# A change to a kernel

A Trainium2 kernel in raw Bass. Each change is traced through the code before it is run; then its result is given, and at the end why.

## The kernel

This version passes the check below. Parts that the changes do not touch are left out, as marked.

~~~python
from contextlib import ExitStack
import concourse.bass as bass
from concourse import mybir
ALU = mybir.AluOpType
ACT = mybir.ActivationFunctionType
AX = mybir.AxisListType
F32 = mybir.dt.float32
I32 = mybir.dt.int32
P = 128
NODES, DIM = 12500, 256
NB = -(-NODES // P)
CHUNK = 4
NCH = -(-NB // CHUNK)
ROWS = NCH * CHUNK * P
LAST = NB - (NCH - 1) * CHUNK
KC = DIM // P
# ... lines 17 to 28 left out
LOT = 4
HELD = 21
SPAN = 32
PLACED = 58
EARLY = 20
class Ctx:
# ... lines 35 to 45 left out
    def sb(self, name, shape, dt=F32):
        return self.stack.enter_context(self.nc.sbuf_tensor(f"{self.stage}_{name}", list(shape), dt))
    def ps(self, name, shape, dt=F32):
        return self.stack.enter_context(self.nc.psum_tensor(f"{self.stage}_{name}", list(shape), dt))
    def sem(self, name):
        self.sems.append(self.nc.alloc_semaphore(f"{self.stage}_{name}"))
        return self.sems[-1]
class Link:
    def __init__(self, eng, sem, base=0):
        self.eng, self.sem, self.base, self.n = eng, sem, base, 0
# ... lines 56 to 63 left out
    K = {
        "ident": c.sb("ident", [P, P]), "ones": c.sb("ones", [P, P]),
        "iota": c.sb("iota", [P, P]), "iotai": c.sb("iotai", [P, P], I32),
        "low": c.sb("low", [P, 1]), "eps": c.sb("eps", [P, 1]), "bneps": c.sb("bneps", [P, 1]),
    }
# ... lines 69 to 86 left out
def sort_keys(nc, K, name, src, dst, keys, tag, own, tables):
    M = keys[0].shape[1]
    LB, PB = M.bit_length() - 1, P.bit_length() - 1
    E = src.shape[0]
    full = E // P
    rest = E - full * P
# ... lines 93 to 228 left out
class FirstTables:
    SLOTS, LOT, STORES = 7, 8, 4
    def __init__(self, nc, K, name, xin, ws, table, copies):
        self.nc, self.K, self.name, self.ws, self.copies = nc, K, name, ws, copies
        self.xv, self.tv = (t.rearrange("(b p) d -> p b d", p=P) for t in (xin, table))
# ... lines 234 to 237 left out
    def place(self, c):
        L, C = self.LOT, self.ws.shape[2]
        self.x = [c.sb(f"x{s}", [P, 2, DIM]) for s in range(2 * L)]
        self.xn = [c.sb(f"xn{s}", [P, 2, DIM]) for s in range(L)]
        self.xT = [c.sb(f"xT{h}", [P, KC, 2, P]) for h in range(2)]
        self.rows = [c.sb(f"rows{s}", [P, 2, C]) for s in range(self.STORES)]
        self.stats = c.sb("stats", [P, 2 * L, 6])
        self.mv, self.sd, self.rstd, self.off = ([c.sb(f"{n}{h}", [P, 2 * L, w]) for h in range(2)]
                                                 for n, w in (("mv", 2), ("sd", 1), ("rstd", 1), ("off", 1)))
        self.xTp = [c.ps(f"xTp{h}", [P, KC, 2, P]) for h in range(2)]
        self.hp = [c.ps(f"hp{j}", [P, 512]) for j in range(2)]
        self.x_in = [c.sem(f"x_in{s}") for s in range(2 * L)]
        self.stored = [c.sem(f"stored{s}") for s in range(self.STORES)]
# ... lines 251 to 268 left out
    def count(self, dve, slot, half):
        nc, mv = self.nc, self.mv[slot % 2]
# ... lines 271 to 362 left out
class RouterOrder:
    SLOTS, LOCAL, SEP, PIECES, BURST = 6, 4, 32, 7, 7
    def __init__(self, nc, K, c, name, words, src, dst, sorted_keys, seps, firsts, start, count):
        self.nc, self.K, self.src, self.dst, self.start, self.count = nc, K, src, dst, start, count
        self.sorted_keys, self.seps, self.firsts = sorted_keys, seps, firsts
        self.words = sorted_keys.rearrange("(w o) -> w o", o=1)
        E = src.shape[0]
# ... lines 370 to 372 left out
        SEP = self.SEP
# ... lines 374 to 384 left out
        self.below, self.at = c.sb(f"{name}below", [P, NB]), c.sb(f"{name}at", [P, NB])
# ... lines 386 to 439 left out
    def vector(self, dve, banks):
        nc, K, keys, M = self.nc, self.K, self.keys, self.M
        tt, ts = nc.vector.tensor_tensor, nc.vector.tensor_scalar
        link = Link(dve, self.made)
# ... lines 444 to 468 left out
        link.n = 2
# ... lines 470 to 536 left out
        below, at, SEP = self.below, self.at, self.SEP
# ... lines 538 to 582 left out
class EdgeSums:
    G, LAG = 46, 3
    def __init__(self, nc, K, c, cols, H, F, table, sorted_keys, start, count, nodes, made, fill, starti, rsum, endi, has):
        self.nc, self.K, self.cols, self.H, self.table = nc, K, cols, H, table
        self.nodes, self.made = nodes, made
        self.fill, self.rsum, self.sorted_keys, self.start, self.count = fill, rsum, sorted_keys, start, count
        self.W, self.D, self.X = H + F, F // H, 2 * H + F
        self.endi, self.has, self.starti = endi, has, starti
# ... lines 591 to 624 left out
    def split_keys(self, dve):
        nc, cols, has, first, tmpn = self.nc, self.cols, self.has, self.first, self.tmpn
        dst, dstf, inner, before = self.dst, self.dstf, self.lone, self.run
        link = Link(dve, self.ready)
        ts, tt, copy = nc.vector.tensor_scalar, nc.vector.tensor_tensor, nc.vector.tensor_copy
# ... lines 630 to 650 left out
        link(nc.vector.scalar_tensor_tensor(out=tmpn[:, :], in0=self.start[:, :], scalar=-1.0,
                                            in1=self.count[:, :], op0=ALU.add, op1=ALU.add))
# ... lines 653 to 698 left out
        nc, H, W, X = self.nc, self.H, self.W, self.X
        tt, ts, scan = nc.vector.tensor_tensor, nc.vector.tensor_scalar, nc.vector.tensor_tensor_scan
        link = Link(dve, self.piece, g * (self.HIGHS + self.SUMS))
# ... lines 702 to 714 left out
        link(nc.vector.scalar_tensor_tensor(out=score, in0=score, scalar=SLOPE, in1=score, op0=ALU.mult, op1=ALU.max))
# ... lines 716 to 727 left out
        nc, H, W, D = self.nc, self.H, self.W, self.D
        link = Link(dve, self.piece, g * (self.HIGHS + self.SUMS) + self.HIGHS)
# ... lines 730 to 744 left out
        nc, K, H, W, D, X, NG = self.nc, self.K, self.H, self.W, self.D, self.X, self.NG
# ... lines 746 to 753 left out
            met, join = c.sb("met", [P, X]), c.sb("join", [P, 3, W])
# ... lines 755 to 832 left out
def edge_layout(nc, K, name, keys, cols, lay, lasts, arena, table, slot, room, landed):
    KB = cols // P
    assert keys.shape[1] == cols and KB % 4 == 0
    with Ctx(nc, name) as c:
        parts, at = [], 0
# ... lines 838 to 850 left out
        before = c.sb("before", [P, 1])
# ... lines 852 to 866 left out
        here, there, after = nodef[:, 1:cols + 1], nodef[:, 0:cols], nodef[:, 2:cols + 2]
        with nc.Block() as block:
# ... lines 869 to 934 left out
            def _(dve):
                link = Link(dve, ch)
                tt, ts, stt = nc.vector.tensor_tensor, nc.vector.tensor_scalar, nc.vector.scalar_tensor_tensor
# ... lines 938 to 1004 left out
def sum_messages(nc, K, name, tiles, H, table, lay, sums, room, beside, landed, begun=0):
    W, R, D, G, T = DIM + H, DIM + 2 * H, DIM // H, H // 4, SPAN
# ... lines 1007 to 1011 left out
    HELD = 4
    assert tiles % T == 0 and N % 2 == 1 and H % 4 == 0 and T % BANKS == 0 and LOTS % RING == 0 and LOTS % HELD == 0
    with Ctx(nc, name) as c:
# ... lines 1015 to 1024 left out
        to = [c.sb(f"to{q}", [P, LOT, P]) for q in range(RING)]
# ... lines 1026 to 1046 left out
        with nc.Block() as block:
            @block.sync
            def _(sp):
                def load_src(a, k):
                    sp.dma_start(src[a][:, :], lay["srcs"][:, bass.ds(k * T, T)]).then_inc(src_in[a], 16)
                def load_meta(a, k):
                    sp.dma_start(side[a][:, :, :], lay["side"][:, bass.ds(k * T, T), :]).then_inc(meta_in[a], 16)
# ... lines 1054 to 1090 left out
            def _(pool):
                def gather(a, u):
                    nc.gpsimd.indirect_dma_start(
                        slot[a][:, u, :], None, table,
                        bass.IndirectOffsetOnAxis(ap=src[a][:, u:u + 1], axis=0)).then_inc(landed[a], 16)
                def again(i, r):
                    pool.wait_ge(src_in[r], i * 16 + 32)
                    for q in range(LOTS):
                        pool.wait_ge(summed, i * (2 * T) + r * T + (q + 1) * LOT + RING * LOT)
                        pool.sem_inc(passed, 1)
                        for u in range(LOT):
                            gather(r, q * LOT + u)
                for a in range(2):
                    pool.wait_ge(src_in[a], 16)
                    pool.sem_inc(passed, 1)
# ... lines 1106 to 1112 left out
            def _(act):
                def rows_to(a, k, q, turn):
# ... lines 1115 to 1117 left out
                    for u in range(LOT):
                        ab = nc.scalar.activation(to[s][:, u, :], K["iota"][:, :], ACT.Abs,
                                                  bias=mark[a][:, q * LOT + u:q * LOT + u + 1])
# ... lines 1121 to 1219 left out
            def _(dve):
                tt, stt, ts = nc.vector.tensor_tensor, nc.vector.scalar_tensor_tensor, nc.vector.tensor_scalar
# ... lines 1222 to 1399 left out
class Sums:
    def __init__(self, nc, c, sums, lasts, acc):
        self.nc, self.rows, self.lasts, self.acc = nc, sums.rearrange("r (u w) -> (r u) w", u=LOT), lasts, acc
        self.arrived = [c.sem(f"sums_arrived{s}") for s in range(2)]
        self.ready = c.sem("sums_ready")
# ... lines 1405 to 1421 left out
def begin(nc, c, x, xp, arena, fill, layers):
    extra = ROWS - NODES
    copied = c.sem("x_copied")
# ... lines 1425 to 1429 left out
    with Ctx(nc, "begin") as s:
        loaded, ch = s.sem("loaded"), s.sem("ch")
        work = []
        for w, att_src, att_dst, ws, at in layers:
            F = w.shape[1]
# ... lines 1435 to 1438 left out
        with nc.Block() as block:
            @block.sync
            def _(sp):
                for w, att_src, att_dst, ws, at, F, att, prod in work:
                    sp.dma_start(ws[:, :, at:at + F], w.rearrange("(k p) f -> p k f", p=P)).then_inc(loaded, 16)
# ... lines 1444 to 1466 left out
def node_tables(nc, K, name, xin, ws, table, bias):
    N, XS, HS = NB // 2, 4, 4
    assert NB % 2 == 0
    C, TW = ws.shape[2], table.shape[1]
    with Ctx(nc, name) as c:
        x = [c.sb(f"x{s}", [P, 2, DIM]) for s in range(XS)]
        xn = [c.sb(f"xn{h}", [P, 2, DIM]) for h in range(2)]
# ... lines 1474 to 1477 left out
        stats = [c.sb(f"stats{h}", [P, 2, 6]) for h in range(2)]
        mv = [c.sb(f"mv{h}", [P, 2, 2]) for h in range(2)]
        sd = [c.sb(f"sd{h}", [P, 2, 1]) for h in range(2)]
        rstd = [c.sb(f"rstd{h}", [P, 2, 1]) for h in range(2)]
        xTp = [c.ps(f"xTp{h}", [P, KC, 2, P]) for h in range(2)]
        hp = [[c.ps(f"hp{h}{j}", [P, 512]) for j in range(2)] for h in range(2)]
        (var_ready, sd_ready, scaled, off_ready, xn_ready, xT_ready, xT_copied, h_ready, h_copied, counted, more_in,
         blank) = (
            c.sem(n) for n in ("var_ready", "sd_ready", "scaled", "off_ready", "xn_ready", "xT_ready", "xT_copied",
                               "h_ready", "h_copied", "counted", "more_in", "blank"))
        x_in = [c.sem(f"x_in{s}") for s in range(XS)]
        stored = [c.sem(f"stored{s}") for s in range(HS)]
        xv = xin.rearrange("(b p) d -> p b d", p=P)
        tv = table.rearrange("(b p) d -> p b d", p=P)
        with nc.Block() as block:
            @block.sync
            def _(sp):
                for n in range(N):
                    if n >= XS:
                        sp.wait_ge(xn_ready, n - XS + 1)
                    sp.dma_start(x[n % XS][:, :, :], xv[:, 2 * n:2 * n + 2, :]).then_inc(x_in[n % XS], 16)
                    if n == 0:
                        sp.dma_start(more[:, 0:DIM], bias.partition_broadcast(P)).then_inc(more_in, 16)
            @block.vector
            def _(dve):
                def spread(n):
# ... lines 1504 to 1506 left out
                    dve.wait_ge(x_in[n % XS], 16 * (n // XS + 1))
# ... lines 1508 to 1510 left out
                def gather(n):
# ... lines 1512 to 1515 left out
                    m.then_inc(var_ready, 1)
                def scale(n):
                    h = n % 2
                    dve.wait_ge(sd_ready, n + 1)
                    if n >= 2:
                        dve.wait_ge(xn_ready, n - 1)
                    nc.vector.reciprocal(rstd[h][:, :, :], sd[h][:, :, :]).then_inc(scaled, 1)
# ... lines 1523 to 1528 left out
                def copy_h(n):
                    if n >= HS:
                        dve.wait_ge(stored[n % HS], 16 * (n // HS))
# ... lines 1532 to 1551 left out
            def _(act):
                def root(n):
                    act.wait_ge(var_ready, n + 1)
                    nc.scalar.activation(sd[n % 2][:, :, :], mv[n % 2][:, :, 1:2], ACT.Sqrt, bias=K["eps"][:, 0:1])\
                      .then_inc(sd_ready, 1)
# ... lines 1557 to 1559 left out
                def norm(n):
# ... lines 1561 to 1563 left out
                    for j in range(2):
                        m = nc.scalar.activation(xn[n % 2][:, j, :], x[n % XS][:, j, :], ACT.Identity,
                                                 bias=off[n % 2][:, j, :], scale=rstd[n % 2][:, j, :])
                    m.then_inc(xn_ready, 1)
# ... lines 1568 to 1575 left out
            def _(pe):
                def turn(n):
                    pe.wait_ge(xn_ready, n + 1)
# ... lines 1579 to 1598 left out
            def _(pool):
                for n in range(N):
                    pool.wait_ge(h_copied, n + 1)
                    pool.dma_start(tv[:, 2 * n:2 * n + 2, :], rows[n % HS][:, :, 0:TW]).then_inc(stored[n % HS], 16)
                for s in range(HS):
                    pool.wait_ge(stored[s], 16 * len(range(s, N, HS)))
def finish_and_route(nc, K, name, acc, H, xin, xout, gamma, ws, table, keep, arena, sums, start, count, fill, starti):
    D = DIM // H
    N, R, AHEAD, LATE = NB // 2, 4, 10, 8
    C, TW = ws.shape[2], table.shape[1]
# ... lines 1609 to 1611 left out
    with Ctx(nc, name) as c:
        rden = c.sb("rden", [P, NB, H])
        begins = c.sb("begins", [P, NB])
        dest = c.sem("dest")
# ... lines 1616 to 1619 left out
        room = arena[:, arena.shape[1] - 4 * R * DIM:].rearrange("p (q s j d) -> p q s j d", q=2, s=R, j=2)
        y, u = ([room[:, q, s, :, :] for s in range(R)] for q in range(2))
        at = arena.shape[1] - 4 * R * DIM - 4 * DIM
        xn = [arena[:, at + s * 2 * DIM:at + (s + 1) * 2 * DIM].rearrange("p (j d) -> p j d", j=2) for s in range(2)]
        xT = ring("xT", [P, KC, 2, P], 2)
        stats, mv, sd, rstd, off = (ring(n, [P, 2, w]) for n, w in (
# ... lines 1626 to 1630 left out
        (par_in, inverted, divided, counted, var_ready, sd_ready, scaled, off_ready, normed, gained, done,
         counted2, var2_ready, sd2_ready, scaled2, off2_ready, xn_ready, xT_ready, xT_copied, h_ready, h_copied,
         kept, placed) = (c.sem(n) for n in (
# ... lines 1634 to 1636 left out
        x_in = [c.sem(f"x_in{s}") for s in range(R)]
        stored = [c.sem(f"stored{s}") for s in range(R)]
        blocks = lambda d: d.rearrange("(b p) d -> p b d", p=P)
        xv, ov, tv = blocks(xin), blocks(xout), blocks(table)
        heads = lambda a: a.rearrange("p b (h d) -> p b h d", h=H)
        gains = par[:, :].unsqueeze(1).to_broadcast([P, 2, DIM])
        with nc.Block() as block:
            @block.sync
            def _(sp):
                def load(n):
                    sp.dma_start(x[n % R][:, :, :], xv[:, 2 * n:2 * n + 2, :]).then_inc(x_in[n % R], 16)
                sp.dma_start(par[:, :], gamma.partition_broadcast(P)).then_inc(par_in, 16)
# ... lines 1649 to 1678 left out
            def _(act):
                def root(n):
                    act.wait_ge(var_ready, n + 1)
                    nc.scalar.activation(sd[n % R][:, :, :], mv[n % R][:, :, 1:2], ACT.Sqrt,
                                         bias=K["eps"][:, 0:1]).then_inc(sd_ready, 1)
                def norm(n):
# ... lines 1685 to 1687 left out
                    for j in range(2):
                        m = nc.scalar.activation(u[n % R][:, j, :], t[n % R][:, j, :], ACT.Identity,
                                                 bias=off[n % R][:, j, :], scale=rstd[n % R][:, j, :])
                    m.then_inc(normed, 1)
                def store(n):
                    act.wait_ge(done, n + 1)
                    act.dma_start(ov[:, 2 * n:2 * n + 2, :], y[n % R][:, :, :]).then_inc(stored[n % R], 16)
                def root2(n):
                    act.wait_ge(var2_ready, n + 1)
                    nc.scalar.activation(sd2[n % R][:, :, :], mv2[n % R][:, :, 1:2], ACT.Sqrt,
                                         bias=K["eps"][:, 0:1]).then_inc(sd2_ready, 1)
                def norm2(n):
# ... lines 1700 to 1702 left out
                    for j in range(2):
                        m = nc.scalar.activation(xn[n % 2][:, j, :], y[n % R][:, j, :], ACT.Identity,
                                                 bias=off2[n % R][:, j, :], scale=rstd2[n % R][:, j, :])
                    m.then_inc(xn_ready, 1)
# ... lines 1707 to 1718 left out
                for s in range(R):
                    act.wait_ge(stored[s], 16 * len(range(s, N, R)))
            @block.tensor
            def _(pe):
                def turn(n):
                    pe.wait_ge(xn_ready, n + 1)
# ... lines 1725 to 1746 left out
            def _(dve):
                tt, stt = nc.vector.tensor_tensor, nc.vector.scalar_tensor_tensor
# ... lines 1749 to 1764 left out
                def gather(n):
# ... lines 1766 to 1768 left out
                    m.then_inc(var_ready, 1)
                def scale(n):
                    dve.wait_ge(sd_ready, n + 1)
                    nc.vector.reciprocal(rstd[n % R][:, :, :], sd[n % R][:, :, :]).then_inc(scaled, 1)
# ... lines 1773 to 1779 left out
                def finish(n):
                    dve.wait_ge(x_in[n % R], 16 * (n // R + 1))
                    if n >= R:
                        dve.wait_ge(stored[n % R], 16 * (n // R))
                        dve.wait_ge(xn_ready, n - R + 1)
# ... lines 1785 to 1815 left out
def normalise(nc, K, dve, link, x, stats, mv, sd, rstd, xn, var_ready, sd_ready, passed, count, J):
    for j in range(J):
        m = nc.vector.bn_stats(stats[:, j, :], x[:, j, :])
    link(m)
    dve.sem_inc(passed, 1)
    for j in range(J):
        m = nc.vector.bn_aggr(mv[:, j, :], stats[:, j, :])
    m.then_inc(var_ready, 1)
    dve.wait_ge(sd_ready, count)
    link(nc.vector.reciprocal(rstd[:, 0:J, :], sd[:, 0:J, :]))
    for j in range(J):
        m = nc.vector.tensor_scalar(xn[:, j, :], x[:, j, :], mv[:, j, 0:1], rstd[:, j, :], ALU.subtract, ALU.mult)
    return m
def mixing_weights(nc, c, name, arena, wr, br, w1, b1, bn1, w2, b2, bn2, wo, bo):
    NE = w1.shape[0]
    size = NE * KC * DIM
    big = [arena[:, q * size:(q + 1) * size] for q in range(3)]
    w = {"wrs": c.sb(f"{name}wrs", [P, KC, NE]), "brs": c.sb(f"{name}brs", [P, NE]), "bos": c.sb(f"{name}bos", [P, NE, DIM]),
         "par": c.sb(f"{name}par", [P, 2, 5, NE * KC]), "w_in": c.sem(f"{name}w_in"), "big_in": [c.sem(f"{name}big_in{q}") for q in range(3)],
# ... lines 1835 to 1850 left out
def mix_experts(nc, K, name, acc, H, bias, xin, xout, beta, lifted, w, order, sums):
    wrs, brs, bos, w_in = w["wrs"], w["brs"], w["bos"], w["w_in"]
    w1s, w2s, wos = w["big"]
    NE = brs.shape[1]
    par = w["par"][:, :, :, :].rearrange("p l q (e k) -> p l q e k", k=KC)
    NT = CHUNK * P
    YPC = 2 * NE
    LINKS, XLINKS, AHEAD = 6, 6, 2
    at = lambda i, J: slice(i % HELD * CHUNK, i % HELD * CHUNK + J)
    with Ctx(nc, name) as c:
        scale, shift = c.sb("scale", [P, 2, NE, KC]), c.sb("shift", [P, 2, NE, KC])
        x, xn = (c.sb(n, [P, CHUNK, DIM]) for n in ("x", "xn"))
        par_a, rden = c.sb("bias", [P, DIM]), c.sb("rden", [P, CHUNK, H])
        par_b = c.sb("beta", [P, DIM])
# ... lines 1865 to 1867 left out
        stats, mv = c.sb("stats", [P, CHUNK, 6]), c.sb("mv", [P, CHUNK, 2])
        sd, rstd = c.sb("sd", [P, CHUNK, 1]), c.sb("rstd", [P, CHUNK, 1])
# ... lines 1870 to 1874 left out
        (par_ready, root_ready, x_in, var_ready, sd_ready, xn_ready, xT_ready, xT_copied, logits_ready,
         scores_ready, exp_ready, biased, h1_ready, h1_done, h2_ready, h2_done, y_ready,
         y_used, x_used, ysum_ready, stored, passed, ch, normalised, bias_in, raised,
         lifted_out) = (c.sem(n) for n in (
# ... lines 1879 to 1882 left out
        xv = xin.rearrange("(b p) d -> p b d", p=P)
        ov, lv = (t.rearrange("(b p) d -> p b d", p=P) for t in (xout, lifted))
        with nc.Block() as block:
            @block.sync
            def _(sp):
                sp.dma_start(x[:, :, :], xv[:, 0:CHUNK, :]).then_inc(x_in, 16)
                sp.dma_start(par_a[:, :], bias.partition_broadcast(P)).then_inc(bias_in, 16)
                sp.dma_start(par_b[:, :], beta.partition_broadcast(P)).then_inc(bias_in, 16)
                order.load(sp)
                def load(i, J=CHUNK):
                    sp.wait_ge(x_used, i + 1)
                    sp.dma_start(x[:, 0:J, :], xv[:, bass.ds(i * CHUNK + CHUNK, J), :]).then_inc(x_in, 16)
# ... lines 1895 to 1902 left out
            def _(pool):
                def store(i, J=CHUNK):
                    pool.wait_ge(ysum_ready, i + 1)
                    rows = acc[:, at(i, J), 0:DIM]
                    pool.dma_start(ov[:, bass.ds(i * CHUNK, J), :], rows).then_inc(stored, 16)
                    pool.wait_ge(stored, i * 16 + 16)
# ... lines 1909 to 1911 left out
                    pool.dma_start(lv[:, bass.ds(i * CHUNK, J), :], rows).then_inc(lifted_out, 16)
# ... lines 1913 to 1927 left out
                def outputs(i):
                    return lambda n: pool.wait_ge(y_ready, i * YPC + 2 * n + 1)
# ... lines 1930 to 1940 left out
            def _(act):
# ... lines 1942 to 1945 left out
                def root(i, J=CHUNK):
                    act.wait_ge(var_ready, i + 1)
                    nc.scalar.activation(sd[:, 0:J, :], mv[:, 0:J, 1:2], ACT.Sqrt, bias=K["eps"][:, 0:1])\
                      .then_inc(sd_ready, 1)
# ... lines 1950 to 1954 left out
                def step(i, J, later):
                    act.wait_ge(scores_ready, i + 1)
                    nc.scalar.activation(wgt[:, 0:J, :], wgt[:, 0:J, :], ACT.Exp).then_inc(exp_ready, 1)
                    for e in range(NE):
                        for l, (pp, hs, ready, done) in enumerate(((h1p, h1s, h1_ready, h1_done),
                                                                   (h2p, h2s, h2_ready, h2_done))):
                            for m in range(KC):
                                act.wait_ge(ready, i * (NE * KC) + e * KC + m + 1)
                                nc.scalar.activation(hs[e % 2][:, m, 0:J * P], pp[m][:, 0:J * P], ACT.Relu,
                                                     bias=shift[:, l, e, m:m + 1], scale=scale[:, l, e, m:m + 1])\
# ... lines 1965 to 1976 left out
            def _(pe):
                pe.wait_ge(w_in, 16 * w["loads"])
                def turn(i, J=CHUNK):
                    pe.wait_ge(xn_ready, i + 1)
# ... lines 1981 to 1993 left out
                def step(i, J, later, level=None):
                    Q = J // 2
                    def free(e, q):
                        pe.wait_ge(y_used, i * YPC + e * Q + q + (1 if Q == 2 or e == 0 else 2))
# ... lines 1998 to 2006 left out
                    for e in range(NE):
# ... lines 2008 to 2020 left out
                        for j in range(J):
# ... lines 2022 to 2026 left out
                            if j % 2:
                                mm.then_inc(y_ready, 1)
# ... lines 2029 to 2042 left out
            def _(dve):
                link = Link(dve, ch)
                dve.sem_inc(y_used, 2)
# ... lines 2046 to 2055 left out
                def normal(i, J=CHUNK):
                    link = Link(dve, normalised, i * XLINKS)
                    rows, share = acc[:, at(i, J), 0:DIM], rden[:, 0:J, :]
                    heads = lambda t: t.rearrange("p j (h d) -> p j h d", h=H)
                    dve.wait_ge(sums.ready, i + 1)
                    link(nc.vector.reciprocal(share, acc[:, at(i, J), DIM:DIM + H]))
# ... lines 2062 to 2065 left out
                    dve.wait_ge(x_in, i * 16 + 16)
                    link(nc.vector.tensor_tensor(rows, rows, x[:, 0:J, :], ALU.add))
                    dve.sem_inc(x_used, 1)
                    normalise(nc, K, dve, link, rows, stats, mv, sd, rstd, xn, var_ready, sd_ready, passed, i + 1,
                              J).then_inc(xn_ready, 1)
                    assert link.n == XLINKS
                def step(i, J, later, looped=False):
                    link = Link(dve, ch, i * LINKS + base)
                    Q = J // 2
                    w, now = wgt[:, 0:J, :], lambda n: i * YPC + n * Q + 2
                    rows = acc[:, at(i, J), 0:DIM]
# ... lines 2077 to 2086 left out
                    for e in range(NE):
                        dve.wait_ge(y_used, now(e))
# ... lines 2089 to 2094 left out
                        for q in range(Q):
                            dve.wait_ge(y_ready, i * YPC + Q * e + q + 1)
# ... lines 2097 to 2101 left out
                            m.then_inc(y_used, 1)
                            if q == 0 and 0 < e < NE - 1 and not looped:
                                next(ordering, None)
                        if e == 0 and later:
                            normal(i + 1, later)
                    dve.wait_ge(y_used, now(NE))
# ... lines 2108 to 2122 left out
def expert_weights(nc, c, name, arena, w1, b1, w2, b2):
    NE, _, HID = w1.shape
    HC = HID // P
    at, parts = 0, []
    for n in (NE * KC * HID, NE * HC * DIM, NE * DIM):
        parts.append(arena[:, at:at + n])
        at += n
    w = {"w1s": parts[0].rearrange("p (e k h) -> p e k h", e=NE, k=KC),
         "w2s": parts[1].rearrange("p (e k h) -> p e k h", e=NE, k=HC),
         "b2s": parts[2].rearrange("p (e d) -> p e d", e=NE), "b1s": c.sb(f"{name}b1s", [P, NE * HC]),
         "w_in": c.sem(f"{name}w_in"), "rest": arena[:, at:]}
# ... lines 2134 to 2138 left out
    def issue(sp):
        with nc.allow_non_contiguous_dma("features of a bias go to the partitions"):
# ... lines 2141 to 2143 left out
def expert_outputs(nc, K, name, xin, z, w, edges, room):
    w1s, w2s, b2s, w_in = w["w1s"], w["w2s"], w["b2s"], w["w_in"]
    NE, HC = w1s.shape[1], w2s.shape[2]
    NT = CHUNK * P
    b1s = w["b1s"][:, :].rearrange("p (e k) -> p e k", e=NE)
    hid = w["rest"][:, 0:2 * HC * NT].rearrange("p (q k t) -> p q k t", q=2, k=HC)
    at = 2 * HC * NT + 2 * CHUNK * DIM
    outs = w["rest"][:, 2 * HC * NT:at].rearrange("p (q j d) -> p q j d", q=2, j=CHUNK)
# ... lines 2152 to 2158 stand in the diff
        sd, rstd = c.sb("sd", [P, CHUNK, 1]), c.sb("rstd", [P, CHUNK, 1])
        hp = [c.ps(f"hp{m}", [P, NT]) for m in range(HC)]
# ... lines 2161 to 2180 stand in the diff
                          .then_inc(stored, 16)
                        sp.wait_ge(stored, i * (16 * NE) + 16 * (e + 1))
                        sp.sem_inc(z_free, 1)
                    if g is not None:
                        edges.store(sp, g, g * G, G)
                G, LAG, NG = edges.G, edges.LAG, edges.NG
                for i in range(LAG):
                    step(i, CHUNK, CHUNK)
# ... lines 2189 to 2197 left out
            def _(pool):
                assert edges.LOTS == 2 * NE and (edges.NG + 1) * edges.LOTS - 1 - edges.AHEAD <= (NCH - 1) * 2 * NE + LAST // 2 * NE
                edges.fetch(pool, y_ready)
            @block.scalar
            def _(act):
                def root(i, J=CHUNK):
                    act.wait_ge(var_ready, i + 1)
                    nc.scalar.activation(sd[:, 0:J, :], mv[:, 0:J, 1:2], ACT.Sqrt, bias=K["eps"][:, 0:1])\
                      .then_inc(sd_ready, 1)
# ... lines 2207 to 2211 left out
                def step(i, J, later, g=None):
                    for e in range(NE):
                        for m in range(HC):
                            act.wait_ge(h_ready, i * (NE * HC) + e * HC + m + 1)
                            nc.scalar.activation(hs[e % 2][:, m, 0:J * P], hp[m][:, 0:J * P], ACT.Gelu,
                                                 bias=b1s[:, e, m:m + 1])\
                              .then_inc(h_done, 1)
                        if e == 1 and later:
                            root(i + 1, later)
                        if e == 2 and g is not None:
                            edges.weigh(act, g, edges.G)
                    if later:
                        copy_xT(i + 1, later)
# ... lines 2225 to 2235 left out
            def _(pe):
                def turn(i, J=CHUNK):
                    pe.wait_ge(xn_ready, i + 1)
                    for k in range(KC):
                        for j in range(J):
                            mm = nc.tensor.transpose(tp[k][:, j, :], xn[:, j, k * P:(k + 1) * P], K["ident"][:, :])
# ... lines 2242 to 2249 left out
                def step(i, J, later):
                    Q = J // 2
                    for e in range(NE):
                        if e + 1 < NE:
                            hidden(i, e + 1, J)
                        elif later:
                            pe.wait_ge(xT_copied, (i + 1) * KC + KC)
                            hidden(i + 1, 0, later)
                        if e == NE - 2 and later:
                            turn(i + 1, later)
                        pe.wait_ge(h_done, i * (NE * HC) + (e + 2) * HC)
                        for j in range(J):
                            if j % 2 == 0:
                                pe.wait_ge(y_used, i * (2 * NE) + Q * e + j // 2 + (1 if Q == 2 or e == 0 else 2))
# ... lines 2264 to 2266 left out
                            if j % 2:
                                mm.then_inc(y_ready, 1)
# ... lines 2269 to 2274 left out
                step(NCH - 2, CHUNK, LAST)
                step(NCH - 1, LAST, 0)
            @block.vector
            def _(dve):
                dve.sem_inc(h_done, HC)
                dve.sem_inc(y_used, 2)
                dve.sem_inc(z_free, 2)
                dve.wait_ge(w_in, 16 * w["loads"])
# ... lines 2283 to 2289 stand in the diff
                def step(i, J, later, g=None, pair=None, half=0):
                    Q = J // 2
                    for e in range(NE):
                        dve.wait_ge(z_free, i * NE + e + 1)
                        for q in range(Q):
                            dve.wait_ge(y_ready, i * (2 * NE) + Q * e + q + 1)
                            nc.vector.tensor_tensor(zs[e % 2][:, 2 * q:2 * q + 2, :], yp[q][:, :, :],
# ... lines 2297 to 2302 stand in the diff
                        if e == 1 and g is not None:
                            edges.highs(dve, g, g * G, G, (edges.rows_in[half], pair * (16 * G) + 16 * G))
                        if e == 3 and g is not None:
                            edges.sums(dve, g, g * G, G)
                G, LAG, NG = edges.G, edges.LAG, edges.NG
                assert NE == 4
                normal(0)
                edges.split_keys(dve)
                for i in range(LAG):
                    step(i, CHUNK, CHUNK)
                for t in range(0, NG // 2 - 1):
                    for half in range(2):
# ... lines 2315 to 2321 stand in the diff
    REST = NODES - (NB - 1) * P
    assert NB % 2 == 0 and REST > 0 and all(a % 2 == 0 for a, _ in PARTS)
    with Ctx(nc, name) as c:
        sums = c.sb("sums", [P, NB, X])
        none = c.sb("none", [P, NB])
        gate = c.sb("gate", [P, NB, NE])
        most = max(b - a for a, b in PARTS)
        own, old, lifted, den = (c.sb(n, [P, most, H]) for n in ("own", "old", "lifted", "den"))
        agg, sq = c.sb("agg", [P, most, F]), c.sb("sq", [P, most, F])
# ... lines 2331 to 2337 stand in the diff
        zs += [c.sb(f"zs{s}", [P, 2, NE * DIM])[:, :, :] for s in range(held, XS)]
        y = [c.sb(f"y{s}", [P, 2, DIM]) for s in range(YS)]
        part0 = [c.sb(f"part0{s}", [P, 2, DIM]) for s in range(YS)]
        diag = [c.sb(f"diag{s}", [P, 2, NE - 1, P]) for s in range(DS)]
        rest = [c.ps(f"rest{s}", [P, 2, DIM]) for s in range(YS)]
        (par_in, score_ready, own_ready, var_ready, sd_ready, top_ready, exp_ready, ch, gated, spread_ready, begun, summed,
         done) = (
            c.sem(n) for n in ("par_in", "score_ready", "own_ready", "var_ready", "sd_ready", "top_ready",
                               "exp_ready", "ch", "gated", "spread_ready", "begun", "summed", "done"))
# ... lines 2347 to 2353 stand in the diff
            def _(sp):
                for q, a in enumerate((bias, gamma, beta)):
                    sp.dma_start(par[:, q, :], a.partition_broadcast(P)).then_inc(par_in, 16)
                for n in range(N):
                    s = n % XS
# ... lines 2359 to 2365 stand in the diff
                for q, (a, b) in enumerate(PARTS):
                    for u in range(a, b):
                        nc.gpsimd.indirect_dma_start(sums[:, u, :], None, rsum,
                                                     bass.IndirectOffsetOnAxis(ap=endi[:, u:u + 1], axis=0))\
                            .then_inc(sums_in[q], 16)
            @block.tensor
# ... lines 2372 to 2378 stand in the diff
                    for j in range(2):
                        for e in range(1, NE):
                            mm = nc.tensor.matmul(rest[n % YS][:, j, :], diag[n % DS][:, j, e - 1, :],
                                                  zs[s][:, j, e * DIM:(e + 1) * DIM], start=(e == 1), stop=(e == NE - 1))
                    mm.then_inc(summed, 1)
            @block.scalar
            def _(act):
                def weigh(q, n):
# ... lines 2387 to 2390 left out
                    act.wait_ge(var_ready, q + 1)
                    nc.scalar.activation(var[:, 0:n, :], var[:, 0:n, :], ACT.Sqrt, bias=K["eps"][:, 0:1])\
                      .then_inc(sd_ready, 1)
                    act.wait_ge(top_ready, q + 1)
                    nc.scalar.activation(sc[:, 0:n, :], sc[:, 0:n, :], ACT.Exp).then_inc(exp_ready, 1)
                def store(n):
                    s = n % YS
                    act.wait_ge(done, n + 1)
                    if n < N - 1:
                        act.dma_start(ov[:, 2 * n:2 * n + 2, :], y[s][:, :, :]).then_inc(stored[s], 16)
                    else:
                        act.dma_start(out[(NB - 2) * P:(NB - 1) * P, :], y[s][:, 0, :]).then_inc(stored[s], 16)
                        act.dma_start(out[(NB - 1) * P:NODES, :], y[s][0:REST, 1, :]).then_inc(stored[s], 16)
                def widen(part, n):
# ... lines 2405 to 2407 left out
                    for j in range(2):
                        for e in range(1, NE):
                            m = nc.scalar.activation(diag[n % DS][:, j, e - 1, :], K["ident"][:, :], ACT.Identity,
                                                     scale=gate[:, 2 * n + j, e:e + 1])
# ... lines 2412 to 2420 left out
                for q in range(YS):
                    act.wait_ge(stored[q], 16 * (len(range(q, N, YS)) + (q == (N - 1) % YS)))
            @block.vector
            def _(dve):
                link = Link(dve, ch)
                tt, ts, stt = nc.vector.tensor_tensor, nc.vector.tensor_scalar, nc.vector.scalar_tensor_tensor
                def choose(part, a, b):
# ... lines 2428 to 2437 left out
                    link(tt(got, got, has[:, a:b].unsqueeze(2).to_broadcast([P, n, X]), ALU.mult))
                    link(tt(high, high, none[:, a:b].unsqueeze(2).to_broadcast([P, n, H]), ALU.add))
                    link(tt(w_own, asn[:, a:b, :], adn[:, a:b, :], ALU.add))
                    link(stt(out=w_own, in0=w_own, scalar=SLOPE, in1=w_own, op0=ALU.mult, op1=ALU.max))
# ... lines 2442 to 2454 left out
                    link(tt(heads(g), heads(hn[:, a:b, :]), spread(w_own), ALU.mult))
# ... lines 2456 to 2464 left out
                    dve.sem_inc(var_ready, 1)
                    dve.wait_ge(sd_ready, part + 1)
# ... lines 2467 to 2482 left out
                    link(nc.vector.tensor_reduce(mn[:, :, 0], score, AX.X, ALU.max))
                    link(tt(score, score, wide(mn, NE), ALU.subtract))
                    dve.sem_inc(top_ready, 1)
                    dve.wait_ge(exp_ready, part + 1)
                    link(tt(score, score, beaten, ALU.mult))
                    link(nc.vector.tensor_reduce(mn[:, :, 0], score, AX.X, ALU.add))
                    link(nc.vector.reciprocal(mn, mn))
                    link(tt(gate[:, a:b, :], score, wide(mn, NE), ALU.mult))
# ... lines 2491 to 2502 stand in the diff
                        dve.wait_ge(stored[n % YS], 16 * (n // YS))
                    dve.wait_ge(begun, n + 1)
                    dve.wait_ge(summed, n + 1)
                    tt(y[n % YS][:, :, :], part0[n % YS][:, :, :], rest[n % YS][:, :, :], ALU.add).then_inc(done, 1)
                link(ts(none[:, :], has[:, :], -LOW, LOW, ALU.mult, ALU.add))
                for part, (a, b) in enumerate(PARTS):
                    choose(part, a, b)
                    for n in range(a // 2, b // 2):
# ... lines 2511 to 2515 left out
def gnn_two_layers(nc, a, out):
    def dram(name, shape, dt=F32):
        return nc.dram_tensor(name, shape, dt).ap()
    with Ctx(nc, "k") as c:
        K = make_constants(nc, c)
        xs = [dram(f"x{j}", (ROWS, DIM)) for j in range(4)]
        heads = [a[f"L{q}_gnn_att_src"].shape[0] for q in range(2)]
        H, NE = a["L1_ffn_att_src"].shape
        F = H * NE
        arena = c.sb("arena", [P, 2 * SPAN * (DIM + 2 * max(heads))])[:, :]
        sizes = [KC * (DIM + 2 * n) for n in heads]
        room = c.sb("ws", [P, sum(sizes)])[:, :]
        wide = [room[:, sum(sizes[:q]):sum(sizes[:q + 1])].rearrange("p (k f) -> p k f", k=KC) for q in range(2)]
        wide.append(c.sb("wsr", [P, KC, F + 2 * H])[:, :, :])
        fill = dram("rfill", (a["L1_ffn_edge_index"].shape[1], H))
        copies = begin(nc, c, a["x"], xs[0], arena, fill,
# ... lines 2532 to 2535 left out
        mixing, load_mixing = mixing_weights(
            nc, c, "f0", arena, a[f + "Wr"], a[f + "br"], a[f + "W1"], a[f + "b1"],
# ... lines 2538 to 2540 left out
        experts, load_experts = expert_weights(nc, c, "f1", arena, a[f + "W1"], a[f + "b1"], a[f + "W2"], a[f + "b2"])
        router = a["L1_ffn_edge_index"]
        RE = router.shape[1]
# ... lines 2544 to 2548 left out
        E = a["src"].shape[0]
# ... lines 2550 to 2559 left out
        with Ctx(nc, "g0") as g:
            words = g.sb("words", [P, 2 * slots])
            keys = [words[:, j * slots:(j + 1) * slots] for j in range(2)]
            sort_keys(nc, K, "sk", a["src"], a["dst"], keys, KEY | 1 << NODE_BITS, True,
                      FirstTables(nc, K, "g0nt", xs[0], wide[0], htab[0], copies))
# ... lines 2565 to 2567 left out
            landed = [g.sem(f"landed{j}") for j in range(2)]
            edge_layout(nc, K, "el", keys[settled(slots)], cols, lay, lasts, arena, htab[0], slot,
# ... lines 2570 to 2573 left out
            mix_experts(nc, K, "f0", acc, heads[0], a["L0_gnn_bias"], xs[0], xs[2], a["L1_gnn_beta"], xs[1],
                        mixing, order, Sums(nc, g, sums[0], lasts, acc))
        C = F + 2 * H
        table = dram("rtab", (NB * P, C))
        made = arena[:, NE * a["L1_ffn_W1"].shape[2] * (KC + DIM // P) + NE * DIM:][:, 0:NB * C]\
            .rearrange("p (b w) -> p b w", w=C)
        with Ctx(nc, "g1") as g:
            node_tables(nc, K, "g1nt", xs[2], wide[1], htab[1], a["L1_gnn_bias"])
            acc = g.sb("acc", [P, HELD * CHUNK, DIM + heads[1]])
            sum_messages(nc, K, "g1sm", tiles, heads[1], htab[1], lay, sums[1],
                         acc[:, :, :].rearrange("p b w -> p (b w)"), load_experts,
                         [g.sem(f"landed{a}") for a in range(2)])
            finish_and_route(nc, K, "g1fa", acc, heads[1], xs[1], xs[3], a["L1_gnn_gamma"], wide[2],
                             table, made, arena, Sums(nc, g, sums[1], lasts, acc), rstart, rcount, fill, starti)
        with Ctx(nc, "r") as r:
            f = "L1_ffn_"
            z = dram("z", (ROWS, NE * DIM))
            nodes = r.sb("nodes", [P, NB, C])[:, :, :]
            asn, hn, adn = nodes[:, :, 0:H], nodes[:, :, H:H + F], nodes[:, :, H + F:C]
            endi, has = r.sb("endi", [P, NB], I32)[:, :], r.sb("has", [P, NB])[:, :]
            rsum = dram("rsum", (RE, C))
            with Ctx(nc, "re") as e:
                edges = EdgeSums(nc, K, e, rcols, H, F, table, rsorted, rstart, rcount, nodes, made, fill,
                                 starti, rsum, endi, has)
# ... lines 2598 to 2604 stand in the diff
        'L1_gnn_att_dst', 'L1_gnn_bias', 'L1_gnn_gamma', 'L1_gnn_beta', 'L1_ffn_W_gat', 'L1_ffn_att_src',
        'L1_ffn_att_dst', 'L1_ffn_b_gat', 'L1_ffn_ln_gamma', 'L1_ffn_ln_beta', 'L1_ffn_W1', 'L1_ffn_b1', 'L1_ffn_W2',
        'L1_ffn_b2', 'L1_ffn_edge_index']
def kernel(**inputs):
    import numpy as _np
    import concourse.bacc as _bacc
    from concourse import mybir as _mybir
    from concourse.bass_utils import run_bass_kernel_spmd as _run
    nc = _bacc.Bacc("TRN2", target_bir_lowering=False, num_devices=1)
# ... lines 2614 to 2623 left out
~~~

## The check

Each version is built for the chip and then run in the instruction-level simulator with its race detector on. The run must end, and the outputs must be finite and agree with the reference within bounds. A version can fail by a data race, a semaphore race, a deadlock, NaN or inf, wrong values, a read of memory that it has not written, or a refusal by the build. The simulator fills memory that was never written with NaN and refuses most reads of bytes that still belong to an earlier tile. The race detector takes semaphore waits and drains, with what follows from them, as order. Queue order serves between TensorE's matmuls and transposes, except in the row-tile case below; on another engine it does not order a compute instruction's write after an earlier compute instruction's read, whatever the distance. It also counts as data races, when nothing orders them, two engines on one PSUM bank and 32-partition quadrant, reads included; two matmuls from different row tiles of one tiling mode into one bank and quadrant; and two Pool instructions in which different Q7 cores both read or both write the same 16 partitions, the cores being counted from each operand's start partition. A wait on an engine's compute instruction covers its earlier compute instructions. Most reads of SBUF or PSUM bytes last written under another tensor's name are refused, padding included.

## Change 1, to the kernel above

~~~diff
--- before.py
+++ after.py
@@ -2152,7 +2152,8 @@
     xT = w["rest"][:, at:at + KC * NT].rearrange("p (k t) -> p k t", k=KC)
     LINKS = 2
     with Ctx(nc, name) as c:
-        x, xn = room[:, 0:CHUNK * DIM].rearrange("p (j d) -> p j d", j=CHUNK), c.sb("xn", [P, CHUNK, DIM])
+        xs, xn = (room[:, 0:CHUNK * DIM].rearrange("p (j d) -> p j d", j=CHUNK), w["rest"][:, at + KC * NT:at + KC * NT + CHUNK * DIM].rearrange("p (j d) -> p j d", j=CHUNK)),\
+            c.sb("xn", [P, CHUNK, DIM])
         zs = [outs[:, j, :, :] for j in range(2)]
         hs = [hid[:, j, :, :] for j in range(2)]
         stats, mv = c.sb("stats", [P, CHUNK, 6]), c.sb("mv", [P, CHUNK, 2])
@@ -2161,20 +2162,21 @@
         yp = [c.ps(f"yp{m}", [P, 2, DIM]) for m in range(2)]
         tp = [c.ps(f"tp{m}", [P, CHUNK, P]) for m in range(2)]
         names = ("x_in", "var_ready", "sd_ready", "xn_ready", "xT_ready", "xT_copied", "h_ready", "h_done",
-                 "y_ready", "y_used", "z_ready", "z_free", "stored", "passed", "ch")
+                 "y_ready", "y_used", "z_ready", "z_free", "stored", "passed", "ch", "joined")
         (x_in, var_ready, sd_ready, xn_ready, xT_ready, xT_copied, h_ready, h_done, y_ready, y_used, z_ready,
-         z_free, stored, passed, ch) = (c.sem(n) for n in names)
+         z_free, stored, passed, ch, joined) = (c.sem(n) for n in names)
         xv = xin.rearrange("(b p) d -> p b d", p=P)
         zv = z.rearrange("(b p) f -> p b f", p=P)
         with nc.Block() as block:
             @block.sync
             def _(sp):
-                sp.dma_start(x[:, :, :], xv[:, 0:CHUNK, :]).then_inc(x_in, 16)
+                sp.dma_start(xs[0], xv[:, 0:CHUNK, :]).then_inc(x_in, 16)
                 edges.load_keys(sp)
                 def step(i, J, later, g=None):
                     if later:
-                        sp.wait_ge(xn_ready, i + 1)
-                        sp.dma_start(x[:, 0:later, :], xv[:, bass.ds(i * CHUNK + CHUNK, later), :]).then_inc(x_in, 16)
+                        if i:
+                            sp.wait_ge(joined, i * NE)
+                        sp.dma_start(xs[(i + 1) % 2][:, 0:later, :], xv[:, bass.ds(i * CHUNK + CHUNK, later), :]).then_inc(x_in, 16)
                     for e in range(NE):
                         sp.wait_ge(z_ready, i * NE + e + 1)
                         sp.dma_start(zv[:, bass.ds(i * CHUNK, J), e * DIM:(e + 1) * DIM], zs[e % 2][:, 0:J, :])\
@@ -2283,7 +2285,7 @@
                 def normal(i, J=CHUNK):
                     link = Link(dve, ch, i * LINKS)
                     dve.wait_ge(x_in, i * 16 + 16)
-                    normalise(nc, K, dve, link, x, stats, mv, sd, rstd, xn, var_ready, sd_ready, passed, i + 1,
+                    normalise(nc, K, dve, link, xs[i % 2], stats, mv, sd, rstd, xn, var_ready, sd_ready, passed, i + 1,
                               J)\
                         .then_inc(xn_ready, 1)
                     assert link.n == LINKS
@@ -2297,6 +2299,9 @@
                                                     b2s[:, e, :].unsqueeze(1).to_broadcast([P, 2, DIM]), ALU.add)\
                               .then_inc(y_used, 1)
                         dve.wait_ge(y_used, i * (2 * NE) + Q * (e + 1) + 2)
+                        nc.vector.tensor_tensor(zs[e % 2][:, 0:J, :], zs[e % 2][:, 0:J, :], xs[i % 2][:, 0:J, :], ALU.add)\
+                            .then_inc(joined, 1)
+                        dve.wait_ge(joined, i * NE + e + 1)
                         dve.sem_inc(z_ready, 1)
                         if e == 0 and later:
                             normal(i + 1, later)
@@ -2315,7 +2320,7 @@
                         step(t * 2 + (LAG + half), CHUNK, CHUNK, t * 2 + half, t, half)
                 step(NCH - 2, CHUNK, LAST, NG - 2, NG // 2 - 1, 0)
                 step(NCH - 1, LAST, 0, NG - 1, NG // 2 - 1, 1)
-def choose_and_sum(nc, K, name, rsum, endi, has, H, NE, asn, adn, hn, bias, gamma, beta, xin, z, out, arena):
+def choose_and_sum(nc, K, name, rsum, endi, has, H, NE, asn, adn, hn, bias, gamma, beta, z, out, arena):
     F, X = H * NE, 2 * H + H * NE
     PARTS = ((0, 8), (8, 24), (24, 56), (56, NB))
     N, XS, YS, DS, LATE = NB // 2, 12, 4, 2, 2
@@ -2331,7 +2336,6 @@
         mean, var = c.sb("mean", [P, most, 1]), c.sb("var", [P, most, 1])
         par = c.sb("par", [P, 3, F])
         sc, beat, one = (c.sb(n, [P, most, NE]) for n in ("sc", "beat", "one"))
-        x = [c.sb(f"x{s}", [P, 2, DIM]) for s in range(XS)]
         held = arena.shape[1] // (2 * NE * DIM)
         zs = [arena[:, s * 2 * NE * DIM:(s + 1) * 2 * NE * DIM].rearrange("p (j f) -> p j f", j=2)
               for s in range(min(held, XS))]
@@ -2347,7 +2351,7 @@
         sums_in = [c.sem(f"sums_in{q}") for q in range(len(PARTS))]
         x_in = [c.sem(f"x_in{s}") for s in range(XS)]
         stored = [c.sem(f"stored{s}") for s in range(YS)]
-        xv, zv = xin.rearrange("(b p) d -> p b d", p=P), z.rearrange("(b p) f -> p b f", p=P)
+        zv = z.rearrange("(b p) f -> p b f", p=P)
         ov = out[0:(NB - 2) * P, :].rearrange("(b p) d -> p b d", p=P)
         with nc.Block() as block:
             @block.sync
@@ -2359,7 +2363,6 @@
                     if n >= XS:
                         sp.wait_ge(begun, n - XS + 1)
                         sp.wait_ge(summed, n - XS + 1)
-                    sp.dma_start(x[s][:, :, :], xv[:, 2 * n:2 * n + 2, :]).then_inc(x_in[s], 16)
                     sp.dma_start(zs[s], zv[:, 2 * n:2 * n + 2, :]).then_inc(x_in[s], 16)
             @block.gpsimd
             def _(pool):
@@ -2372,7 +2375,7 @@
             def _(pe):
                 for n in range(N):
                     s = n % XS
-                    pe.wait_ge(x_in[s], 32 * (n // XS + 1))
+                    pe.wait_ge(x_in[s], 16 * (n // XS + 1))
                     pe.wait_ge(spread_ready, n + 1)
                     if n >= YS:
                         pe.wait_ge(done, n - YS + 1)
@@ -2491,12 +2494,11 @@
                     dve.sem_inc(gated, 1)
                 def begin(n):
                     s = n % XS
-                    dve.wait_ge(x_in[s], 32 * (n // XS + 1))
+                    dve.wait_ge(x_in[s], 16 * (n // XS + 1))
                     if n >= YS:
                         dve.wait_ge(done, n - YS + 1)
                     for j in range(2):
-                        m = stt(out=part0[n % YS][:, j, :], in0=zs[s][:, j, 0:DIM], scalar=gate[:, 2 * n + j, 0:1],
-                                in1=x[s][:, j, :], op0=ALU.mult, op1=ALU.add)
+                        m = ts(part0[n % YS][:, j, :], zs[s][:, j, 0:DIM], gate[:, 2 * n + j, 0:1], None, ALU.mult)
                     m.then_inc(begun, 1)
                 def add(n):
                     if n >= YS:
@@ -2598,7 +2600,7 @@
                 expert_outputs(nc, K, "f1", xs[3], z, experts, edges, room)
                 edges.finish()
             choose_and_sum(nc, K, "cs", rsum, endi, has, H, NE, asn, adn, hn, a[f + "b_gat"], a[f + "ln_gamma"],
-                           a[f + "ln_beta"], xs[3], z, out, arena)
+                           a[f + "ln_beta"], z, out, arena)
 _INS = ['x', 'src', 'dst', 'L0_gnn_W', 'L0_gnn_att_src', 'L0_gnn_att_dst', 'L0_gnn_bias', 'L0_ffn_Wr', 'L0_ffn_br',
         'L0_ffn_W1', 'L0_ffn_b1', 'L0_ffn_g1', 'L0_ffn_be1', 'L0_ffn_m1', 'L0_ffn_v1', 'L0_ffn_W2', 'L0_ffn_b2',
         'L0_ffn_g2', 'L0_ffn_be2', 'L0_ffn_m2', 'L0_ffn_v2', 'L0_ffn_Wo', 'L0_ffn_bo', 'L1_gnn_W', 'L1_gnn_att_src',
~~~

### Trace

1. The hunks in order:
   - 2152: `x` becomes `xs`. Slot 0 is the old 1024 columns of `room`; slot 1 is 1024 columns of `w["rest"]` (inside `arena`) after `xT`.
   - 2161: new semaphore `joined`. SP loads `xs[0]` and then `xs[(i + 1) % 2]`, and its wait on `xn_ready` becomes `if i: sp.wait_ge(joined, i * NE)`. Both loads increment `x_in`.
   - 2283: `normal(i)` reads `xs[i % 2]`.
   - 2297: DVE adds x into `zs[e % 2]`, increments `joined`, waits, then increments `z_ready`.
   - 2315, 2331, 2347, 2598: `choose_and_sum` loses `xin`, its `x` ring and `xv`.
   - 2359, 2372, 2491: the x load is gone and the waits on `x_in[s]` drop from 32 to 16 per turn. The fused multiply-add of `part0` becomes `ts(..., ALU.mult)`.

2. Slot 1's size. `arena` has 2·32·(256 + 2·max heads) columns. The rest begins at NE·HID·4 + NE·256, and slot 1 ends 2·HC·512 + 2·4·256 + 1024 + 1024 columns into it. With HID 256 and 8 heads, that is 5120 + 6144 = 11264 of 17408. With HID 512 and 8 heads, it is 9216 + 8192 = 17408, an exact fit. HID and the head count are not printed, so an overrun is not established.

3. Who else holds slot 1's columns? `made` starts where the rest starts: NE·HID·(KC + 2) + NE·DIM. It is NB·C = 98·6H columns long. For H = 8 that is 4704, below the slot start of 5120 with HID 256. Its use by `EdgeSums` is in lines left out. A conflict would need a larger H, and H is not printed. All these views carry the tensor name of `arena`, so no rename is involved.

4. Slot reuse. SP step i loads x(i+1) into the slot that held x(i-1).
   - The readers of x(i-1) are `normal(i-1)` and the four adds of step i-1.
   - After step i-1, `joined` stands at 4·i. For i = 1 the wait is for 4, the adds of step 0 on slot 0, before x(2) goes there. For i = 12 it is 48. For i = 23 it is 92, and x(24) with two blocks goes to slot 0.
   - The adds follow `normal(i-1)` on DVE, and a wait on an engine's compute instruction covers its earlier compute instructions.
   - For i = 0 the slot is fresh. Reuse of the bytes is ordered.

5. The semaphore `x_in` under the new issue times. The SP lines are, in order:
   - `sp.dma_start(xs[0], xv[:, 0:CHUNK, :]).then_inc(x_in, 16)`
   - `edges.load_keys(sp)`
   - `step(0, CHUNK, CHUNK)`, where `if i:` is false, so at once `sp.dma_start(xs[1][:, 0:later, :], ...).then_inc(x_in, 16)`.
   
   On DVE, `normal(0)` has `dve.wait_ge(x_in, 16)` and then reads `xs[0]`. Can 16 come from anything but the first load? Before the change, SP stood at `sp.wait_ge(xn_ready, 1)`. That comes after `normal(0)` had seen 16, so one load was in flight. Now both loads may be in flight together, each posting 16 single increments from the engines that take part. Eight from x(0) and eight from x(1) make 16 while half of x(0) has not landed.

6. Does queue order help, both loads being on SP? The Trainium skill's DMA page says completion is not FIFO per issuing engine. It also names this very case: two DMAs in flight on one semaphore let a wait pass before the earlier has fully landed, and each in-flight slot needs its own semaphore. So it does not help. The body of `load_keys` is left out. By its name it issues key loads, and no printed line between the two x loads waits for the first. The finding stands on the printed lines: the wait for 16 can be met by different increments, and the read of `xs[0]` is then unordered with its own load.

7. Does it recur later? x(2) is issued in SP step 1, after SP has waited for `z_ready` 1 to 4 in step 0. `z_ready` 2 comes from DVE after `normal(1)` at e == 0, which waited for `x_in` 32. So x(0) and x(1) are both in before x(2) starts. For step 12, x(13) is issued after `z_ready` 48, beyond `normal(12)`. For step 23, x(24) likewise follows `normal(23)`. Only the first pair overlaps.

8. The new add on DVE.
   - It reads `zs[e % 2]`, written by the bias adds, which `dve.wait_ge(y_used, i * (2 * NE) + Q * (e + 1) + 2)` covers. For i = 0, e = 0 that is 4: two primed plus two.
   - It reads `xs[i % 2]`, whose load was waited for in `normal(i)` (subject to step 5 for i = 0).
   - The in-place output has the same pattern as its input, and all operands are SBUF at partition 0, so the instruction is legal.
   - `dve.wait_ge(joined, i * NE + e + 1)` gives 1 at the first and 100 at the last (24·4 + 4). Then `z_ready` rises, and SP's store of `zs` sees the finished add. That closes.

9. Deadlock? SP step i waits for `joined` 4i, reached by DVE in step i-1, which needs x(i) from SP step i-1. For i = 1: DVE step 0 needs x(1), issued at once. DVE also needs `z_free`, which SP raises in step 0. There is no cycle.

10. Values. z now stores z_e + x. The gates are `score * reciprocal(sum)` over the kept experts, so they sum to 1 up to rounding. Σ g_e(z_e + x) = Σ g_e z_e + x, and the residual is kept. The last chunk adds two blocks with J = 2, matching what is loaded.

11. `choose_and_sum`. Each slot now gets one load per turn, 16. For n = 0 both waits are 16; for n = 12, slot 0, 32; for n = 48, slot 0, 16·5 = 80. The reload of a slot waits for `begun` and `summed` of n - 12, so the count cannot mix turns. `ts` with second scalar `None` and only op0 multiplies by a [P, 1] gate; the optional op1 is the builder's matter, and no printed line contradicts it. No printed use of `x` or `xv` remains.

12. Weighing. The risk of step 5 is present at the start of the expert block, in every schedule as a missing order. It is met before anything in `choose_and_sum`. It is first a wait on `x_in` that two loads can meet, and the possible data race on `xs[0]` follows from it. The space and `made` questions rest on unprinted sizes. The forecast is a semaphore race on `x_in` between the loads of x(0) and x(1), at the wait for 16.

Verdict before the run: it fails with a semaphore race (chance of passing: 14 in 100).

### Result

The version failed with a semaphore race.

~~~text
SemaphoreRace: DVE (I-82862) waits for semaphore $122 f1_x_in >= 16, which can be met by SP (I-74603) (incremented it to 16) and also by SP (I-74606) (incremented it to 32): on hardware the wait may pass after either.
~~~

## Trying a fix

Step 5 found it: I-74603 and I-74606 are the SP loads of x(0) and x(1), both raising `f1_x_in` ($122), and DVE waits for 16. The second load's increments must follow the first's full count; only step 0 lacks this, so one SP wait there suffices.

~~~diff
--- before.py
+++ after.py
@@ -2177,4 +2177,6 @@
                         if i:
                             sp.wait_ge(joined, i * NE)
+                        else:
+                            sp.wait_ge(x_in, 16)
                         sp.dma_start(xs[(i + 1) % 2][:, 0:later, :], xv[:, bass.ds(i * CHUNK + CHUNK, later), :]).then_inc(x_in, 16)
                     for e in range(NE):
~~~

With only x(0) issued, SP's wait for 16 has one source, and x(1) raises `x_in` to 32 strictly after the increments that DVE counts. No cycle arises, since x(0) depends on nothing. Later loads follow `z_ready`, hence `normal(i)`. Both slots and the early issue before `xn_ready` remain. The main risk is a hidden second fault: slot 1 in `arena` may meet `made`, whose readers are left out. Chance of passing: 85 in 100.

The patched version passed the check.

The run confirms that the new wait closes the race and creates no deadlock; the patched version was not run on a chip. It cures the fault: x(1) cannot raise `x_in` before x(0) has its full 16. It gives up the overlap of these two loads. One semaphore per slot would keep it, untried here. The passing run names no conflict between slot 1 and `made`, the risk that the forecast raised over left-out readers.

## Why change 1 failed

The deciding rule is from the Trainium skill's DMA page: a DMA's semaphore counts engines that finish independently, and only its full 16 says that its data has landed. For a wait for at least a count, a further increment is safe when it is ordered after the wait, or after the increments that the wait counted.

The old kernel had the first kind of order: `sp.wait_ge(xn_ready, i + 1)` held load i + 1 until `normal(i)` was past its wait. The patch supplies the second kind.

A chip could be harmed by the unpatched version: `normalise` could read a part of `xs[0]` that has not landed (not run).

The trace in hindsight. The forecast was right. Step 5 decided it by adding increments of both loads up to the wait for 16; step 6 ruled out SP queue order, and step 7 confined the overlap to the first pair. Step 6 leaned on the left-out body of `load_keys`, and said so; the message confirms that nothing there ordered the loads enough. Steps 2 and 3 left open the size of slot 1 and its overlap with `made`. The patched version keeps both placements, and the new add and the 16-per-turn counts too, so under the checker those doubts close for this case's shapes.

To carry over. When a single buffer becomes two and the wait before the next load is moved to the buffer's last reader, check whether that wait also kept only one load in flight on a shared completion semaphore, especially on the first trip where the new wait is skipped.
